# A change to a kernel

A Trainium2 kernel in raw Bass. Each change is traced through the code before it is run; then its result is given, and at the end why.

## The inputs

From the reference program:

~~~python
kernel_name = 'mk_adj_resnorm_d4_adj_r2_e2d566'
~~~

The reference program's inputs, by name, type and shape:

~~~text
x: float32 [4096, 128]
adj: float32 [4096, 4096]
L0_gnn_W_in: float32 [128, 128]
L0_gnn_W_out: float32 [128, 128]
L1_gnn_t: float32 [1]
L1_gnn_alpha: float32 [1]
L1_gnn_W: float32 [128, 128]
L1_gnn_b: float32 [128]
L2_gnn_W0: float32 [3, 128, 128]
L2_gnn_b0: float32 [128]
L2_gnn_W1: float32 [3, 128, 128]
L2_gnn_b1: float32 [128]
L3_gnn_beta1: float32 [1]
L3_gnn_beta2: float32 [1]
~~~

## The kernel

This version passes the check below. Parts that the changes do not touch are left out, as marked.

~~~python
import concourse.bass as bass
from concourse import mybir
from contextlib import ExitStack
def build_gnn_stack(nc, x, adj, w_in, w_out, alpha, w1t, b1, w2a, b2a, w2b, b2b, beta1, beta2, out):
    fp32 = mybir.dt.float32
    fp32r = mybir.dt.float32r
    ALU = mybir.AluOpType
    ACT = mybir.ActivationFunctionType
    AX = mybir.AxisListType
    P = 128
    N, D = x.shape
    NT = N // P
    Q = 32
    NA = P // Q
    RANGE = N // NA
    CH = 512
    NCH = N // CH
    TPC = CH // P
    GR = CH // Q
    NQ = 4
    QC = RANGE // NQ
    NU = 2 * NQ
    SETS = QC // Q // 2
    FR = 4
    TR = 4
    OC = N // 2
    OT = 2
    NO = NT // OT
    EPS = 1e-5
    NEG = -1e9
    LEAK = 0.3
    NORM_MIN2 = 1e-24
    KINDS = ["in", "l1", "cheb1", "cheb2", "cheb1", "cheb2f"]
    AGG_DVE = [1, 3, 5]
    X_PASSES = [0, 1, 3, 5]
    LN_PASSES = [0, 1, 5]
    ELU_PASSES = [3, 5]
    FOLD_PASSES = [0, 1, 2, 3, 4]
    def nth(passes, p, k):
        return NCH * passes.index(p) + k
    ctx = ExitStack()
    with ctx:
        def sb(name, shape, dt=fp32):
            return ctx.enter_context(nc.sbuf_tensor(name, shape, dt))
        def sem(name):
            return ctx.enter_context(nc.semaphore(name))
        sc = sb("sc", [P, 3])
        ident = sb("ident", [P, P])
# ... lines 49 to 54 left out
        rn = sb("rn", [P, TPC])
        ring = sb("ring", [P, FR, GR * QC])
        with ExitStack() as passes_ctx:
            def sb_a(name, shape, dt=fp32):
                return passes_ctx.enter_context(nc.sbuf_tensor(name, shape, dt))
# ... lines 60 to 84 left out
        PT2 = 2 * P
# ... lines 86 to 91 left out
        o_s = sb("o_s", [P, PT2])
        hr = sb("hr", [P, 2, D])
        hy = sb("hy", [P, 2, D])
        hz = sb("hz", [P, 2, D])
# ... lines 96 to 99 left out
        q_l = sb("q_l", [P, 2, P], fp32r)
        mx = sb("mx", [P, 2, 4])
        nmx = sb("nmx", [P, 4])
        esum = sb("esum", [P, NT])
        rsum = sb("rsum", [P, 2])
        x3_d = nc.dram_tensor("x3_d", [N, D], fp32, kind="Internal").ap()
        h_d = nc.dram_tensor("h_d", [N, D], fp32, kind="Internal").ap()
        hk_d = nc.dram_tensor("hk_d", [P, N], fp32, kind="Internal").ap()
        psum = ctx.enter_context(nc.psum_tensor("psum", [P, 8, CH], fp32))
# ... lines 109 to 113 left out
        loaded = [sem(f"loaded{i}") for i in range(FR)]
# ... lines 115 to 144 left out
        xt_done = sem("xt_done")
        s_ready = sem("s_ready")
        s_masked = sem("s_masked")
        masked = sem("masked")
        max_ready = sem("max_ready")
        exp_done = sem("exp_done")
        tp_done = sem("tp_done")
        ev_high = sem("ev_high")
        ev_low = sem("ev_low")
# ... lines 154 to 156 left out
        v_split = sem("v_split")
# ... lines 158 to 161 left out
        pv_done = sem("pv_done")
        o_staged = sem("o_staged")
        ot_ready = sem("ot_ready")
        h_done = sem("h_done")
        h_ready = sem("h_ready")
        hs_ready = sem("hs_ready")
        hss_ready = sem("hss_ready")
        hrn_ready = sem("hrn_ready")
        h_stored = sem("h_stored")
        hy_free = sem("hy_free")
        hns_ready = sem("hns_ready")
        hx_ready = sem("hx_ready")
        hk_ready = sem("hk_ready")
# ... lines 175 to 182 left out
        def pairs(eng, body):
            body(0, 0)
            body(1, 1)
            with eng.Fori(1, NCH // 2) as m:
                body(m * 2, 0)
                body(m * 2 + 1, 1)
        def before(passes, p, k):
            whole = NCH * len([q for q in passes if q < p])
            return whole + k if p in passes else whole
        def wait_apart(eng, semaphore, value):
            eng.wait_ge(semaphore, value)
            eng.sem_inc(carried, 1)
        def wait_some(eng, semaphore, value):
            if not (isinstance(value, int) and value <= 0):
                eng.wait_ge(semaphore, value)
        def attention(eng, step):
            for tt in range(4):
                step(0, tt, True, tt >= 2, False)
            with eng.Fori(1, NT // 4 - 1) as g:
                for tt in range(4):
                    step(g, tt, True, True, True)
            for tt in range(4):
                step(NT // 4 - 1, tt, True, True, True)
            for tt in range(4):
                step(NT // 4, tt, False, tt < 2, True)
        def next_tile(g, tt):
            return (g, tt + 1) if tt < 3 else (g + 1, 0)
        def pt_cut(w, tt):
            return (slice(None), slice(4 * w, 4 * w + 4), slice(tt % 2 * P, (tt % 2 + 1) * P))
        def row(ap):
            return ap.rearrange("p a d -> p (a d)")
        class Steps:
            def __init__(self, eng, semaphore, base):
                self.eng, self.semaphore, self.base, self.n = eng, semaphore, base, 0
            def inc(self, instruction):
                instruction.then_inc(self.semaphore, 1)
                self.n += 1
            def wait(self):
                self.eng.wait_ge(self.semaphore, self.base + self.n)
        block = ctx.enter_context(nc.Block())
        @block.sync
        def _(sp):
            for sweep in range(2):
                for n in range(NO):
                    sp.wait_ge(o_pe, sweep * NO + n + 1)
                    sp.wait_ge(o_act, sweep * (OT * NO) + OT * (n + 1))
                    sp.wait_ge(o_dve, sweep * NO + n + 1)
                    src = adj[n * OT * P:(n + 1) * OT * P, sweep * OC:(sweep + 1) * OC]
                    sp.dma_start(ring[:, n % FR, :].rearrange("p (t c) -> p t c", t=OT),
                                 src.rearrange("(t p) c -> p t c", p=P)).then_inc(loaded[n % FR], 16)
            sp.wait_ge(o_pe, 2 * NO + FR)
            sp.wait_ge(o_act, OT * (2 * NO + FR))
            sp.wait_ge(o_dve, 2 * NO + FR)
            for p in range(6):
                with sp.Fori(0, NCH) as k:
                    for h in range(NQ):
                        wait_apart(sp, transposed, k * (2 * NQ) + (2 * NQ * NCH * p + 2 * h + 2))
                        for a in range(NA):
                            c0 = RANGE * a + QC * h
                            src = adj[bass.ds(k * CH, CH), c0:c0 + QC]
                            dst = ring[Q * a:Q * (a + 1), h, :].rearrange("p (g c) -> p g c", c=QC)
                            sp.dma_start(dst, src.rearrange("(g q) c -> q g c", q=Q)).then_inc(loaded[h], 16)
            sp.wait_ge(transposed, 2 * NQ * NCH * 6 + 2 * FR)
            for layer in range(2):
                if layer == 1:
                    sp.wait_ge(pv_done, NT // 2)
                    sp.wait_ge(hk_stored, 16 * (NT // 2))
                    sp.dma_start(xt[:, :], hk_d).then_inc(h_loaded[0], 16)
                    sp.wait_ge(h_stored, 16 * (NT // 2))
                    sp.dma_start(xn[:, :, :], h_d.rearrange("(t p) d -> p t d", p=P)).then_inc(h_loaded[1], 16)
                with sp.Fori(0, NT // 4) as g:
                    for tt in range(4):
                        wait_apart(sp, tp_done, g * 32 + (8 * NT * layer + 8 * tt + 8))
                        sp.dma_start(ring[:, tt, :], adj[bass.ds(g * 4 * P + tt * P, P), :])\
                          .then_inc(loaded[tt], 16)
        N_CONSTS = 11
        LOADS_O = 2 * NO // FR * 16
        LOADS_P = LOADS_O + 6 * NCH * NA * 16
        @block.tensor
        def _(pe):
            pe.sem_inc(o_pe, FR)
# ... lines 264 to 268 left out
            pe.wait_ge(consts, 16 * N_CONSTS)
            pe.wait_ge(x_in, 16 * (1 + NA))
            pe.wait_ge(ident_ready, 4)
            with pe.Fori(0, 2) as sweep:
                pe.wait_ge(o_res, sweep + 1)
                for n in range(NO):
                    pe.wait_ge(loaded[n % FR], sweep * (LOADS_O // 2) + 16 * (n // FR + 1))
                    tile = ring[:, n % FR, :].rearrange("p (t c) -> p t c", t=OT)
                    for t in range(OT):
# ... lines 278 to 295 left out
                def multiply(k, parity, u):
                    pe.wait_ge(transposed, NU * NCH * p + k * NU + u + 1 + 2 * FR)
                    for s in range(SETS):
                        b = u * SETS + s
                        last = nc.tensor.matmul(psum[:, parity, :], xf[:, p % 2, b, :], tring[:, u % TR, s, :],
                                                start=(b == 0), stop=(b == NT - 1))
                    last.then_inc(mm_done, 1)
# ... lines 303 to 335 left out
                def chunk(k, parity):
                    first = isinstance(k, int) and k == 0
                    for u in range(NU):
                        multiply(k, parity, u)
                        if u == 1 and not first:
                            rows(k - 1)
                    if not first:
                        columns(k - 1)
# ... lines 344 to 346 left out
            for layer in range(2):
                R0 = NT * layer
                G0 = NT // 2 * layer
                pe.wait_ge(k_split, 4 * (layer + 1))
                def product(block, last_of_all=False):
                    for u in range(4 * block, 4 * block + 4):
                        for v, probs in ((v_h, pt_h), (v_h, pt_l), (v_l, pt_h)):
                            last = nc.tensor.matmul(psum[:, 6, 0:PT2], v[:, u, :], probs[:, u, :],
                                                    start=(u == 0 and v is v_h and probs is pt_h),
                                                    stop=(u == NT - 1 and v is v_l))
                    if last_of_all:
                        last.then_inc(pv_done, 1)
                def step(g, tt, scores, back, ends):
                    if scores:
                        pe.wait_ge(ql_ready, g * 4 + (R0 + tt + 1))
                    for q in range(4):
                        if scores:
                            pe.wait_ge(s_masked, g * 16 + (4 * (R0 + tt) + q + 1))
                            slot = tt % 2
                            for weights, parts in ((q_h, (k_h, k_l)), (q_l, (k_h,))):
                                for c in range(2):
                                    j = (2 * q + c) * CH
                                    for part in parts:
                                        last = nc.tensor.matmul(psum[:, 2 * (q % 2) + c, :], weights[:, slot, :],
                                                                part[:, j:j + CH],
                                                                start=(weights is q_h and part is k_h),
                                                                stop=(weights is q_l), skip_group_check=True)
                            last.then_inc(s_ready, 1)
                        if back and q == 0:
                            pe.wait_ge(exp_done, g * 4 + (R0 + tt - 1))
                        for w in (2 * q, 2 * q + 1):
                            if ends and tt % 2 == 0 and w < 4:
                                pe.wait_ge(ev_low, g * 32 + (8 * (R0 + tt - 3) + w + 4 + 1 + 2))
                                product(w + 4, last_of_all=(w == 3))
                            if back:
                                pe.wait_ge(ev_low, g * 32 + (8 * (R0 + tt - 2) + w + 1))
                                for i in range(4):
                                    u = 4 * w + i
                                    last = nc.tensor.transpose(psum[:, 4 + w % 2, i * P:(i + 1) * P],
                                                               ring[:, (tt - 2) % 4, u * P:(u + 1) * P], ident[:, :])
                                last.then_inc(tp_done, 1)
                            if back and tt % 2 and w >= 4:
                                if w == 4:
                                    pe.wait_ge(v_split, 2 * (layer + 1))
                                pe.wait_ge(ev_low, g * 32 + (8 * (R0 + tt - 2) + w - 4 + 1 + 2))
                                product(w - 4)
                    if ends and tt % 2 == 0:
                        G = g * 2 + (tt // 2 - 2)
                        pe.wait_ge(o_staged, G + (G0 + 1))
                        if layer == 0:
                            pe.wait_ge(hk_ready, G + 1)
                        else:
                            pe.wait_ge(h_ready, G + G0)
                        for t in range(2):
                            last = nc.tensor.transpose(psum[:, 7, t * P:(t + 1) * P],
                                                       o_s[:, t * P:(t + 1) * P], ident[:, :])
                        last.then_inc(ot_ready, 1)
                    if ends and tt % 2 and layer == 0:
                        pe.wait_ge(hns_ready, g * 2 + (tt // 2 - 1))
                        for t in range(2):
                            last = nc.tensor.transpose(psum[:, 7, PT2 + t * P:PT2 + (t + 1) * P],
                                                       hz[:, t, :], ident[:, :])
                        last.then_inc(hx_ready, 1)
                attention(pe, step)
        SWEEP_STEPS = NO * OT + 4
        POST_STEPS = {"in": 2, "l1": 3, "cheb1": 0, "cheb2": 1, "cheb2f": 6}
        H_STEPS = (2, 5)
        @block.vector
        def _(ve):
            ve.sem_inc(o_dve, FR)
# ... lines 417 to 420 left out
            ve.sem_inc(ev_low, 2)
            ve.wait_ge(x_in, 16 * (1 + NA))
            ve.wait_ge(consts, 16 * N_CONSTS)
            deg_c = psum[:, 4, 0:NT // 2]
            with ve.Fori(0, 2) as sweep:
                steps = Steps(ve, dve_step, sweep * SWEEP_STEPS)
                acc = psum[:, 4:8, :].rearrange("p b c -> p (b c)")
                for n in range(NO):
                    ve.wait_ge(loaded[n % FR], sweep * (LOADS_O // 2) + 16 * (n // FR + 1))
                    tile = ring[:, n % FR, :].rearrange("p (t c) -> p t c", t=OT)
                    for t in range(OT):
                        if n + t == 0:
                            ins = nc.vector.tensor_copy(acc, tile[:, t, :])
                        else:
                            steps.wait()
                            ins = nc.vector.tensor_tensor(acc, acc, tile[:, t, :], ALU.add)
                        steps.inc(ins)
                    steps.wait()
                    ve.sem_inc(o_dve, 1)
                ve.wait_ge(o_mm, sweep + 2)
# ... lines 441 to 483 left out
            def moments(steps, src, tiles):
                for t in range(tiles):
                    last = nc.vector.bn_stats(stats[:, t, :], src[:, t, :])
                steps.inc(last)
                wait_apart(ve, steps.semaphore, steps.base + steps.n)
                for t in range(tiles):
                    last = nc.vector.bn_aggr(mv[:, t, :], stats[:, t, :])
                steps.inc(last)
                steps.wait()
                nc.vector.tensor_scalar(var_s[:, 0:tiles], mv[:, 0:tiles, 1], EPS, None, ALU.add).then_inc(var_ready, 1)
# ... lines 494 to 496 left out
                def transpose(k, u):
                    if u % 2 == 0:
                        ve.wait_ge(loaded[u // 2], LOADS_O + 16 * NA * (NCH * p + 1) + k * (16 * NA))
                    ve.wait_ge(mm_done, NU * NCH * p + k * NU + u + 1)
                    src = ring[:, u // 2, :].rearrange("p (g b q) -> p g b q", g=GR, q=Q)
                    src = src[:, :, u % 2 * SETS:(u % 2 + 1) * SETS, :]
                    dst = tring[:, u % TR].rearrange("p b (g q) -> p g b q", q=Q)
                    nc.vector.transpose(dst, src).then_inc(transposed, 1)
# ... lines 505 to 519 left out
                def ys_free(k):
                    wait_some(ve, xn_copied, before(LN_PASSES, p, k))
                    wait_some(ve, folded, before(FOLD_PASSES, p, k) * (16 * NA))
                    wait_some(ve, x_ready, before(X_PASSES, p, k))
                    if p == 5:
                        wait_some(ve, x3_stored, k * 16)
                def layernorm(k, p_index, src):
                    ve.wait_ge(rstd_ready, k + (p_index + 1))
                    for t in range(TPC):
                        last = nc.vector.tensor_scalar(ys[:, t, :], src[:, t, :], mv[:, t, 0:1], rstd[:, t:t + 1],
                                                       ALU.subtract, ALU.mult)
                    last.then_inc(ys_ready, 1)
# ... lines 532 to 615 left out
                def chunk(k, parity):
                    first = isinstance(k, int) and k == 0
                    for u in range(NU):
                        transpose(k, u)
                        if u == 1 and not first:
                            aggregate(k - 1, 1 - parity)
                        if 3 <= u <= 6 and not first:
                            epilogue(k - 1, u - 3)
# ... lines 624 to 632 left out
            for layer in range(2):
                R0 = NT * layer
                G0 = NT // 2 * layer
                def mask(g, tt):
                    ve.wait_ge(loaded[tt], LOADS_P + 16 * (NT // 4 * layer + 1) + g * 16)
                    nc.vector.tensor_scalar(ring[:, tt, :], ring[:, tt, :], 0.0, NEG, ALU.is_le, ALU.mult)\
                      .then_inc(masked, 1)
                def query_low(g, tt):
                    ve.wait_ge(qh_ready, g * 4 + (R0 + tt + 1))
                    nc.vector.tensor_tensor(q_l[:, tt % 2, :], q_f[:, 1, :], q_h[:, tt % 2, :].bitcast(fp32),
                                            ALU.subtract).then_inc(ql_ready, 1)
                def values_low(part):
                    ve.wait_ge(v_high, 2 * layer + part + 1)
                    half = slice(part * (NT // 2), (part + 1) * (NT // 2))
                    nc.vector.tensor_tensor(v_l[:, half, :], xn[:, half, :], v_h[:, half, :].bitcast(fp32),
                                            ALU.subtract).then_inc(v_split, 1)
                def finish(g, tt):
                    G = g * 2 + (tt // 2 - 2)
                    steps = Steps(ve, h_done, G * H_STEPS[layer] + h_base)
                    ve.wait_ge(ot_ready, G + (G0 + 2))
                    steps.inc(nc.vector.reciprocal(rsum[:, :], esum[:, bass.ds(G * 2, 2)]))
                    steps.wait()
                    for t in range(2):
                        last = nc.vector.tensor_scalar(hr[:, t, :], psum[:, 7, t * D:(t + 1) * D],
                                                       rsum[:, t:t + 1], None, ALU.mult)
                    last.then_inc(h_ready, 1)
                    ve.wait_ge(h_ready, G + (G0 + 1))
                    if layer == 0:
                        ve.wait_ge(hy_free, G + 1)
                        nc.vector.scalar_tensor_tensor(hy[:, :, :], hr[:, :, :], LEAK, hr[:, :, :],
                                                       ALU.mult, ALU.max).then_inc(hs_ready, 1)
                        ve.wait_ge(hs_ready, G + 1)
                        for t in range(2):
                            last = nc.vector.tensor_tensor_reduce(out=hr[:, t, :], in0=hy[:, t, :], in1=hy[:, t, :],
                                                                  scale=1.0, scalar=0.0, op0=ALU.mult, op1=ALU.add,
                                                                  accum_out=ss[:, t:t + 1])
                        steps.inc(last)
                        steps.wait()
                        nc.vector.tensor_scalar(ss[:, 0:2], ss[:, 0:2], NORM_MIN2, None, ALU.max)\
                          .then_inc(hss_ready, 1)
                        ve.wait_ge(hrn_ready, G + 1)
                        for t in range(2):
                            last = nc.vector.tensor_scalar(hz[:, t, :], hy[:, t, :], rn[:, t:t + 1], None, ALU.mult)
                        last.then_inc(hns_ready, 1)
                    else:
                        steps.inc(nc.vector.scalar_tensor_tensor(hy[:, :, :], hr[:, :, :], LEAK, hr[:, :, :],
                                                                 ALU.mult, ALU.max))
                        steps.wait()
                        ve.wait_ge(x3_loaded, G * 16 + 16)
                        steps.inc(nc.vector.tensor_tensor(hy[:, :, :], hy[:, :, :], x3_s[:, :, :], ALU.add))
                        steps.wait()
                        moments(steps, hy, 2)
                        ve.wait_ge(rstd_ready, G + (3 * NCH + 1))
                        ve.wait_ge(out_free, G + 1)
                        for t in range(2):
                            last = nc.vector.tensor_scalar(hz[:, t, :], hy[:, t, :], mv[:, t, 0:1], rstd[:, t:t + 1],
                                                           ALU.subtract, ALU.mult)
                        last.then_inc(out_ready, 1)
                    assert steps.n == H_STEPS[layer], steps.n
                def step(g, tt, scores, back, ends):
                    last_tile = isinstance(g, int) and g * 4 + tt == NT - 1
                    if scores:
                        ve.wait_ge(masked, g * 4 + (R0 + tt + 1))
                    for q in range(4):
                        if scores:
                            wait_apart(ve, s_ready, g * 16 + (4 * (R0 + tt) + q + 1))
                            b = 2 * (q % 2)
                            part = ring[:, tt, q * 2 * CH:(q + 1) * 2 * CH]
                            nc.vector.tensor_tensor_reduce(
                                out=part, in0=psum[:, b:b + 2, :].rearrange("p b c -> p (b c)"), in1=part,
                                scale=1.0, scalar=-3e38, op0=ALU.add, op1=ALU.max,
                                accum_out=mx[:, tt % 2, q:q + 1]).then_inc(s_masked, 1)
                        if back:
                            for w in (2 * q, 2 * q + 1):
                                ve.wait_ge(ev_high, g * 32 + (8 * (R0 + tt - 2) + w + 1))
                                cut = pt_cut(w, tt)
                                nc.vector.tensor_tensor(pt_l[cut], psum[:, 4 + w % 2, :].rearrange(
                                    "p (u i) -> p u i", i=P), pt_h[cut].bitcast(fp32), ALU.subtract)\
                                  .then_inc(ev_low, 1)
                        if ends and tt % 2 and q == 1:
                            finish(g, tt)
                    if scores:
                        ve.wait_ge(s_masked, g * 16 + (4 * (R0 + tt) + 6))
                        nc.vector.tensor_reduce(out=nmx[:, tt:tt + 1], in_=mx[:, tt % 2, :], axis=AX.X, op=ALU.max,
                                                negate=True).then_inc(max_ready, 1)
                        if not last_tile:
                            query_low(*next_tile(g, tt))
                            mask(*next_tile(g, tt))
                    if isinstance(g, int) and g == 0 and tt < 2:
                        values_low(tt)
                for part in range(4):
                    cut = slice(part * (N // 4), (part + 1) * (N // 4))
                    ve.wait_ge(k_high, 4 * layer + part + 1)
                    nc.vector.tensor_tensor(k_l[:, cut], xt[:, cut], k_h[:, cut].bitcast(fp32), ALU.subtract)\
                      .then_inc(k_split, 1)
                query_low(0, 0)
                mask(0, 0)
                attention(ve, step)
                h_base += NT // 2 * H_STEPS[layer]
        @block.scalar
        def _(act):
# ... lines 734 to 751 left out
            with act.Fori(0, 2) as sweep:
                for n in range(NO):
                    act.wait_ge(loaded[n % FR], sweep * (LOADS_O // 2) + 16 * (n // FR + 1))
                    tile = ring[:, n % FR, :].rearrange("p (t c) -> p t c", t=OT)
                    for t in range(OT):
# ... lines 757 to 768 left out
            for p in range(6):
# ... lines 770 to 789 left out
                def elu(k):
                    if p in ELU_PASSES:
                        act.wait_ge(elu_in, k + (before(ELU_PASSES, p, 0) + 1))
                        nc.scalar.activation(ns[:, :, :], ns[:, :, :], ACT.Exp).then_inc(elu_out, 1)
                def columns(k):
                    if p in X_PASSES:
                        wait_apart(act, x_ready, k + (before(X_PASSES, p, 0) + 1))
                        nc.scalar.activation(xt[:, bass.ds(k * CH, CH)], psum[:, 3, :], ACT.Copy).then_inc(xt_done, 1)
                def chunk(k, parity):
                    stage(k, parity)
                    if not (isinstance(k, int) and k == 0):
                        columns(k - 1)
                    elu(k)
# ... lines 803 to 806 left out
            for layer in range(2):
# ... lines 808 to 811 left out
                for part in range(4):
                    cut = slice(part * (N // 4), (part + 1) * (N // 4))
                    nc.scalar.activation(k_h[:, cut], xt[:, cut], ACT.Copy).then_inc(k_high, 1)
                def query_high(g, tt):
                    act.wait_ge(q_made, g * 4 + (R0 + tt + 1))
                    nc.scalar.activation(q_h[:, tt % 2, :], q_f[:, 1, :], ACT.Copy).then_inc(qh_ready, 1)
                def step(g, tt, scores, back, ends):
                    last_tile = isinstance(g, int) and g * 4 + tt == NT - 1
                    G = g * 2 + (tt // 2 - 2)
                    for w in range(8):
                        if ends and tt % 2 == 0 and w == 4:
                            act.wait_ge(pv_done, G + (G0 + 1))
                            act.wait_ge(ot_ready, G + (G0 + 1))
                            nc.scalar.activation(o_s[:, :], psum[:, 6, 0:PT2], ACT.Copy).then_inc(o_staged, 1)
                        if w == 6 and scores and not last_tile:
                            query_high(*next_tile(g, tt))
                        if not back:
                            continue
                        if w == 0 and isinstance(g, int) and g == 0 and tt == 2:
                            act.wait_ge(v_split, 2 * (layer + 1))
                        act.wait_ge(tp_done, g * 32 + (8 * (R0 + tt - 2) + w + 1 + 8 * FR))
                        nc.scalar.activation(pt_h[pt_cut(w, tt)], psum[:, 4 + w % 2, :].rearrange(
                            "p (u i) -> p u i", i=P), ACT.Copy).then_inc(ev_high, 1)
                    if ends and tt % 2 and layer == 0:
                        act.wait_ge(hk_free, G + 1)
                        act.wait_ge(hx_ready, G + 1)
                        nc.scalar.activation(hk[:, :], psum[:, 7, PT2:2 * PT2], ACT.Copy).then_inc(hk_ready, 1)
                    if scores:
                        act.wait_ge(max_ready, g * 4 + (R0 + tt + 1))
                        nc.scalar.activation(ring[:, tt, :], ring[:, tt, :], ACT.Exp, bias=nmx[:, tt:tt + 1],
                                             accum_out=esum[:, bass.ds(g * 4 + tt, 1)]).then_inc(exp_done, 1)
                query_high(0, 0)
                if layer == 1:
                    act.wait_ge(h_loaded[1], 16)
                for part in range(2):
                    half = slice(part * (NT // 2), (part + 1) * (NT // 2))
                    nc.scalar.activation(v_h[:, half, :], xn[:, half, :], ACT.Copy).then_inc(v_high, 1)
                attention(act, step)
        @block.gpsimd
        def _(pool):
            nc.gpsimd.memset(ones[:, :], 1.0).then_inc(ident_ready, 1)
            nc.gpsimd.memset(mhalf[:, :], -0.5).then_inc(ident_ready, 1)
            nc.gpsimd.memset(ident[:, :], 0.0).then_inc(ident_ready, 1)
            pool.wait_ge(ident_ready, 3)
            nc.gpsimd.affine_select(out=ident[:, :], in_=ident[:, :], compare_op=ALU.not_equal, fill=1.0,
# ... lines 857 to 883 left out
            for layer in range(2):
                R0 = NT * layer
                def query(g, tt):
                    if not (layer == 0 and isinstance(g, int) and g * 4 + tt == 0):
                        pool.wait_ge(ql_ready, g * 4 + (R0 + tt))
                    cut = bass.ds(g * (4 * P) + tt * P, P)
                    nc.gpsimd.tensor_tensor(q_f[:, 0, :], k_h[:, cut].bitcast(fp32), k_l[:, cut].bitcast(fp32),
                                            ALU.add).then_inc(q_raw, 1)
                    wait_apart(pool, q_raw, g * 4 + (R0 + tt + 1))
                    nc.gpsimd.tensor_scalar(q_f[:, 1, :], q_f[:, 0, :], sc[:, 1 + layer:2 + layer], None, ALU.mult)\
                      .then_inc(q_made, 1)
                def x3_rows(G):
                    return bass.ds(G * PT2, PT2)
                def step(g, tt, scores, back, ends):
                    G = g * 2 + (tt // 2 - 2)
                    if scores and not (isinstance(g, int) and g * 4 + tt == NT - 1):
                        query(*next_tile(g, tt))
                    if ends and tt % 2 and layer == 0:
                        wait_apart(pool, hs_ready, G + 1)
                        pool.dma_start(h_d[x3_rows(G), :].rearrange("(t p) d -> p t d", p=P), hy[:, :, :])\
                          .then_inc(h_stored, 16)
                        pool.wait_ge(hss_ready, G + 1)
                        nc.gpsimd.tensor_tensor(rn[:, 0:2], ss[:, 0:2], mhalf[:, 0:2], ALU.pow).then_inc(hrn_ready, 1)
                        wait_apart(pool, hk_ready, G + 2)
                        pool.dma_start(hk_d[:, x3_rows(G)], hk[:, :]).then_inc(hk_stored, 16)
                        pool.wait_ge(h_stored, G * 16 + 16)
                        pool.sem_inc(hy_free, 1)
                        pool.wait_ge(hk_stored, G * 16 + 16)
                        pool.sem_inc(hk_free, 1)
                    if ends and tt % 2 and layer == 1:
                        pool.wait_ge(var_ready, G + (3 * NCH + 1))
                        nc.gpsimd.tensor_tensor(rstd[:, 0:2], var_s[:, 0:2], mhalf[:, 0:2], ALU.pow)\
                          .then_inc(rstd_ready, 1)
                        wait_apart(pool, out_ready, G + 1)
                        pool.dma_start(out[x3_rows(G), :].rearrange("(t p) d -> p t d", p=P), hz[:, :, :])\
                          .then_inc(out_done, 16)
                        if not (isinstance(g, int) and g * 2 + tt // 2 - 2 == NT // 2 - 1):
                            pool.dma_start(x3_s[:, :, :], x3_d[x3_rows(G + 1), :].rearrange("(t p) d -> p t d", p=P))\
                              .then_inc(x3_loaded, 16)
                        pool.wait_ge(out_done, G * 16 + 16)
                        pool.sem_inc(out_free, 1)
# ... lines 925 to 933 left out
_INS = ["x", "adj", "L0_gnn_W_in", "L0_gnn_W_out", "L1_gnn_alpha", "L1_gnn_W", "L1_gnn_b",
        "L2_gnn_W0", "L2_gnn_b0", "L2_gnn_W1", "L2_gnn_b1", "L3_gnn_beta1", "L3_gnn_beta2"]
def kernel(**inputs):
# ... lines 937 to 942 left out
    for name in _INS:
# ... lines 944 to 948 left out
        args.append(nc.dram_tensor(f"in_{name}_dram", a.shape, mybir.dt.from_np(a.dtype),
                                   kind="ExternalInput").ap())
    out = nc.dram_tensor("out_dram", (4096, 128), mybir.dt.float32, kind="ExternalOutput").ap()
# ... lines 952 to 955 left out
~~~

## The check

Each version is built for the chip and then run in the instruction-level simulator with its race detector on. The run must end, and the outputs must be finite and agree with the reference within bounds. A version can fail by a data race, a semaphore race, a deadlock, NaN or inf, wrong values, a read of memory that it has not written, or a refusal by the build. The simulator fills memory that was never written with NaN and refuses most reads of bytes that still belong to an earlier tile. The race detector takes semaphore waits and drains, with what follows from them, as order. Queue order serves between TensorE's matmuls and transposes, except in the row-tile case below; on another engine it does not order a compute instruction's write after an earlier compute instruction's read, whatever the distance. It also counts as data races, when nothing orders them, two engines on one PSUM bank and 32-partition quadrant, reads included; two matmuls from different row tiles of one tiling mode into one bank and quadrant; and two Pool instructions in which different Q7 cores both read or both write the same 16 partitions, the cores being counted from each operand's start partition. A wait on an engine's compute instruction covers its earlier compute instructions. Most reads of SBUF or PSUM bytes last written under another tensor's name are refused, padding included.

## Change 1, to the kernel above

~~~diff
--- before.py
+++ after.py
@@ -100,7 +100,7 @@
         q_l = sb("q_l", [P, 2, P], fp32r)
         mx = sb("mx", [P, 2, 4])
         nmx = sb("nmx", [P, 4])
-        esum = sb("esum", [P, NT])
+        esum = sb("esum", [P, NT, 4])
         rsum = sb("rsum", [P, 2])
         x3_d = nc.dram_tensor("x3_d", [N, D], fp32, kind="Internal").ap()
         h_d = nc.dram_tensor("h_d", [N, D], fp32, kind="Internal").ap()
@@ -145,6 +145,7 @@
         xt_done = sem("xt_done")
         s_ready = sem("s_ready")
         s_masked = sem("s_masked")
+        a_loaded = [[sem(f"a_loaded{i}_{q}") for q in range(4)] for i in range(2)]
         masked = sem("masked")
         max_ready = sem("max_ready")
         exp_done = sem("exp_done")
@@ -252,12 +253,13 @@
                     sp.dma_start(xn[:, :, :], h_d.rearrange("(t p) d -> p t d", p=P)).then_inc(h_loaded[1], 16)
                 with sp.Fori(0, NT // 4) as g:
                     for tt in range(4):
-                        wait_apart(sp, tp_done, g * 32 + (8 * NT * layer + 8 * tt + 8))
-                        sp.dma_start(ring[:, tt, :], adj[bass.ds(g * 4 * P + tt * P, P), :])\
-                          .then_inc(loaded[tt], 16)
+                        for q in range(4):
+                            wait_apart(sp, tp_done, g * 32 + (8 * NT * layer + 8 * tt + 2 * q + 2))
+                            cut = slice(q * 2 * CH, (q + 1) * 2 * CH)
+                            sp.dma_start(ring[:, tt, cut], adj[bass.ds(g * 4 * P + tt * P, P), cut])\
+                              .then_inc(a_loaded[tt % 2][q], 16)
         N_CONSTS = 11
         LOADS_O = 2 * NO // FR * 16
-        LOADS_P = LOADS_O + 6 * NCH * NA * 16
         @block.tensor
         def _(pe):
             pe.sem_inc(o_pe, FR)
@@ -348,13 +350,14 @@
                 R0 = NT * layer
                 G0 = NT // 2 * layer
                 pe.wait_ge(k_split, 4 * (layer + 1))
-                def product(block, last_of_all=False):
+                BLOCKS = ({0: 3, 2: 4, 4: 5, 6: 6, 7: 7}, {2: 0, 4: 1, 6: 2})
+                def product(block):
                     for u in range(4 * block, 4 * block + 4):
                         for v, probs in ((v_h, pt_h), (v_h, pt_l), (v_l, pt_h)):
                             last = nc.tensor.matmul(psum[:, 6, 0:PT2], v[:, u, :], probs[:, u, :],
                                                     start=(u == 0 and v is v_h and probs is pt_h),
                                                     stop=(u == NT - 1 and v is v_l))
-                    if last_of_all:
+                    if block == 7:
                         last.then_inc(pv_done, 1)
                 def step(g, tt, scores, back, ends):
                     if scores:
@@ -373,11 +376,15 @@
                                                                 stop=(weights is q_l), skip_group_check=True)
                             last.then_inc(s_ready, 1)
                         if back and q == 0:
-                            pe.wait_ge(exp_done, g * 4 + (R0 + tt - 1))
+                            pe.wait_ge(exp_done, g * 16 + 4 * (R0 + tt - 1))
                         for w in (2 * q, 2 * q + 1):
-                            if ends and tt % 2 == 0 and w < 4:
-                                pe.wait_ge(ev_low, g * 32 + (8 * (R0 + tt - 3) + w + 4 + 1 + 2))
-                                product(w + 4, last_of_all=(w == 3))
+                            if w in BLOCKS[tt % 2] and (ends if tt % 2 == 0 else back):
+                                block = BLOCKS[tt % 2][w]
+                                if block == 0 and isinstance(g, int) and g == 0:
+                                    pe.wait_ge(v_split, 2 * (layer + 1))
+                                tile_2 = R0 + tt - (2 if tt % 2 else 3)
+                                pe.wait_ge(ev_low, g * 32 + (8 * tile_2 + block + 1 + 2))
+                                product(block)
                             if back:
                                 pe.wait_ge(ev_low, g * 32 + (8 * (R0 + tt - 2) + w + 1))
                                 for i in range(4):
@@ -385,22 +392,17 @@
                                     last = nc.tensor.transpose(psum[:, 4 + w % 2, i * P:(i + 1) * P],
                                                                ring[:, (tt - 2) % 4, u * P:(u + 1) * P], ident[:, :])
                                 last.then_inc(tp_done, 1)
-                            if back and tt % 2 and w >= 4:
-                                if w == 4:
-                                    pe.wait_ge(v_split, 2 * (layer + 1))
-                                pe.wait_ge(ev_low, g * 32 + (8 * (R0 + tt - 2) + w - 4 + 1 + 2))
-                                product(w - 4)
-                    if ends and tt % 2 == 0:
-                        G = g * 2 + (tt // 2 - 2)
-                        pe.wait_ge(o_staged, G + (G0 + 1))
-                        if layer == 0:
-                            pe.wait_ge(hk_ready, G + 1)
-                        else:
-                            pe.wait_ge(h_ready, G + G0)
-                        for t in range(2):
-                            last = nc.tensor.transpose(psum[:, 7, t * P:(t + 1) * P],
-                                                       o_s[:, t * P:(t + 1) * P], ident[:, :])
-                        last.then_inc(ot_ready, 1)
+                            if ends and tt % 2 and w == 1:
+                                G = g * 2 + (tt // 2 - 2)
+                                pe.wait_ge(o_staged, G + (G0 + 1))
+                                if layer == 0:
+                                    pe.wait_ge(hk_ready, G + 1)
+                                else:
+                                    pe.wait_ge(h_ready, G + G0)
+                                for t in range(2):
+                                    last = nc.tensor.transpose(psum[:, 7, t * P:(t + 1) * P],
+                                                               o_s[:, t * P:(t + 1) * P], ident[:, :])
+                                last.then_inc(ot_ready, 1)
                     if ends and tt % 2 and layer == 0:
                         pe.wait_ge(hns_ready, g * 2 + (tt // 2 - 1))
                         for t in range(2):
@@ -410,7 +412,7 @@
                 attention(pe, step)
         SWEEP_STEPS = NO * OT + 4
         POST_STEPS = {"in": 2, "l1": 3, "cheb1": 0, "cheb2": 1, "cheb2f": 6}
-        H_STEPS = (2, 5)
+        H_STEPS = (3, 6)
         @block.vector
         def _(ve):
             ve.sem_inc(o_dve, FR)
@@ -633,10 +635,10 @@
             for layer in range(2):
                 R0 = NT * layer
                 G0 = NT // 2 * layer
-                def mask(g, tt):
-                    ve.wait_ge(loaded[tt], LOADS_P + 16 * (NT // 4 * layer + 1) + g * 16)
-                    nc.vector.tensor_scalar(ring[:, tt, :], ring[:, tt, :], 0.0, NEG, ALU.is_le, ALU.mult)\
-                      .then_inc(masked, 1)
+                def mask(g, tt, q):
+                    ve.wait_ge(a_loaded[tt % 2][q], g * 32 + 16 * (NT // 2 * layer + tt // 2 + 1))
+                    part = ring[:, tt, q * 2 * CH:(q + 1) * 2 * CH]
+                    nc.vector.tensor_scalar(part, part, 0.0, NEG, ALU.is_le, ALU.mult).then_inc(masked, 1)
                 def query_low(g, tt):
                     ve.wait_ge(qh_ready, g * 4 + (R0 + tt + 1))
                     nc.vector.tensor_tensor(q_l[:, tt % 2, :], q_f[:, 1, :], q_h[:, tt % 2, :].bitcast(fp32),
@@ -646,11 +648,14 @@
                     half = slice(part * (NT // 2), (part + 1) * (NT // 2))
                     nc.vector.tensor_tensor(v_l[:, half, :], xn[:, half, :], v_h[:, half, :].bitcast(fp32),
                                             ALU.subtract).then_inc(v_split, 1)
-                def finish(g, tt):
+                def finish_rows(g, tt):
                     G = g * 2 + (tt // 2 - 2)
                     steps = Steps(ve, h_done, G * H_STEPS[layer] + h_base)
-                    ve.wait_ge(ot_ready, G + (G0 + 2))
-                    steps.inc(nc.vector.reciprocal(rsum[:, :], esum[:, bass.ds(G * 2, 2)]))
+                    wait_apart(ve, ot_ready, G + (G0 + 2))
+                    steps.inc(nc.vector.tensor_reduce(out=rsum[:, :], in_=esum[:, bass.ds(G * 2, 2), :],
+                                                      axis=AX.X, op=ALU.add))
+                    steps.wait()
+                    steps.inc(nc.vector.reciprocal(rsum[:, :], rsum[:, :]))
                     steps.wait()
                     for t in range(2):
                         last = nc.vector.tensor_scalar(hr[:, t, :], psum[:, 7, t * D:(t + 1) * D],
@@ -670,10 +675,6 @@
                         steps.wait()
                         nc.vector.tensor_scalar(ss[:, 0:2], ss[:, 0:2], NORM_MIN2, None, ALU.max)\
                           .then_inc(hss_ready, 1)
-                        ve.wait_ge(hrn_ready, G + 1)
-                        for t in range(2):
-                            last = nc.vector.tensor_scalar(hz[:, t, :], hy[:, t, :], rn[:, t:t + 1], None, ALU.mult)
-                        last.then_inc(hns_ready, 1)
                     else:
                         steps.inc(nc.vector.scalar_tensor_tensor(hy[:, :, :], hr[:, :, :], LEAK, hr[:, :, :],
                                                                  ALU.mult, ALU.max))
@@ -682,17 +683,25 @@
                         steps.inc(nc.vector.tensor_tensor(hy[:, :, :], hy[:, :, :], x3_s[:, :, :], ALU.add))
                         steps.wait()
                         moments(steps, hy, 2)
+                    assert steps.n == H_STEPS[layer], steps.n
+                def finish_norm(g, tt):
+                    G = g * 2 + (tt // 2 - 2)
+                    if layer == 0:
+                        ve.wait_ge(hrn_ready, G + 1)
+                        for t in range(2):
+                            last = nc.vector.tensor_scalar(hz[:, t, :], hy[:, t, :], rn[:, t:t + 1], None, ALU.mult)
+                        last.then_inc(hns_ready, 1)
+                    else:
                         ve.wait_ge(rstd_ready, G + (3 * NCH + 1))
                         ve.wait_ge(out_free, G + 1)
                         for t in range(2):
                             last = nc.vector.tensor_scalar(hz[:, t, :], hy[:, t, :], mv[:, t, 0:1], rstd[:, t:t + 1],
                                                            ALU.subtract, ALU.mult)
                         last.then_inc(out_ready, 1)
-                    assert steps.n == H_STEPS[layer], steps.n
                 def step(g, tt, scores, back, ends):
-                    last_tile = isinstance(g, int) and g * 4 + tt == NT - 1
+                    more = scores and not (isinstance(g, int) and g * 4 + tt == NT - 1)
                     if scores:
-                        ve.wait_ge(masked, g * 4 + (R0 + tt + 1))
+                        ve.wait_ge(masked, g * 16 + 4 * (R0 + tt + 1))
                     for q in range(4):
                         if scores:
                             wait_apart(ve, s_ready, g * 16 + (4 * (R0 + tt) + q + 1))
@@ -702,6 +711,10 @@
                                 out=part, in0=psum[:, b:b + 2, :].rearrange("p b c -> p (b c)"), in1=part,
                                 scale=1.0, scalar=-3e38, op0=ALU.add, op1=ALU.max,
                                 accum_out=mx[:, tt % 2, q:q + 1]).then_inc(s_masked, 1)
+                        if scores and q == 3:
+                            ve.wait_ge(s_masked, g * 16 + (4 * (R0 + tt) + 6))
+                            nc.vector.tensor_reduce(out=nmx[:, tt:tt + 1], in_=mx[:, tt % 2, :], axis=AX.X,
+                                                    op=ALU.max, negate=True).then_inc(max_ready, 1)
                         if back:
                             for w in (2 * q, 2 * q + 1):
                                 ve.wait_ge(ev_high, g * 32 + (8 * (R0 + tt - 2) + w + 1))
@@ -709,15 +722,14 @@
                                 nc.vector.tensor_tensor(pt_l[cut], psum[:, 4 + w % 2, :].rearrange(
                                     "p (u i) -> p u i", i=P), pt_h[cut].bitcast(fp32), ALU.subtract)\
                                   .then_inc(ev_low, 1)
+                        if more:
+                            mask(*next_tile(g, tt), q)
+                            if q == 1:
+                                query_low(*next_tile(g, tt))
                         if ends and tt % 2 and q == 1:
-                            finish(g, tt)
-                    if scores:
-                        ve.wait_ge(s_masked, g * 16 + (4 * (R0 + tt) + 6))
-                        nc.vector.tensor_reduce(out=nmx[:, tt:tt + 1], in_=mx[:, tt % 2, :], axis=AX.X, op=ALU.max,
-                                                negate=True).then_inc(max_ready, 1)
-                        if not last_tile:
-                            query_low(*next_tile(g, tt))
-                            mask(*next_tile(g, tt))
+                            finish_rows(g, tt)
+                        if ends and tt % 2 and q == 2:
+                            finish_norm(g, tt)
                     if isinstance(g, int) and g == 0 and tt < 2:
                         values_low(tt)
                 for part in range(4):
@@ -726,7 +738,8 @@
                     nc.vector.tensor_tensor(k_l[:, cut], xt[:, cut], k_h[:, cut].bitcast(fp32), ALU.subtract)\
                       .then_inc(k_split, 1)
                 query_low(0, 0)
-                mask(0, 0)
+                for q in range(4):
+                    mask(0, 0, q)
                 attention(ve, step)
                 h_base += NT // 2 * H_STEPS[layer]
         @block.scalar
@@ -816,14 +829,21 @@
                     act.wait_ge(q_made, g * 4 + (R0 + tt + 1))
                     nc.scalar.activation(q_h[:, tt % 2, :], q_f[:, 1, :], ACT.Copy).then_inc(qh_ready, 1)
                 def step(g, tt, scores, back, ends):
-                    last_tile = isinstance(g, int) and g * 4 + tt == NT - 1
+                    more = scores and not (isinstance(g, int) and g * 4 + tt == NT - 1)
+                    exp = scores and not (isinstance(g, int) and g * 4 + tt == 0) or tt == 0
+                    exp = exp and not (isinstance(g, int) and g * 4 + tt == 0)
                     G = g * 2 + (tt // 2 - 2)
                     for w in range(8):
-                        if ends and tt % 2 == 0 and w == 4:
-                            act.wait_ge(pv_done, G + (G0 + 1))
-                            act.wait_ge(ot_ready, G + (G0 + 1))
-                            nc.scalar.activation(o_s[:, :], psum[:, 6, 0:PT2], ACT.Copy).then_inc(o_staged, 1)
-                        if w == 6 and scores and not last_tile:
+                        if exp and w % 2 == 0:
+                            q = w // 2
+                            if q == 0:
+                                act.wait_ge(max_ready, g * 4 + (R0 + tt))
+                            slot = (tt - 1) % 4
+                            part = ring[:, slot, q * 2 * CH:(q + 1) * 2 * CH]
+                            nc.scalar.activation(part, part, ACT.Exp, bias=nmx[:, slot:slot + 1],
+                                                 accum_out=row(esum[:, bass.ds(g * 4 + (tt - 1), 1), q:q + 1]))\
+                              .then_inc(exp_done, 1)
+                        if w == 2 and more:
                             query_high(*next_tile(g, tt))
                         if not back:
                             continue
@@ -832,14 +852,14 @@
                         act.wait_ge(tp_done, g * 32 + (8 * (R0 + tt - 2) + w + 1 + 8 * FR))
                         nc.scalar.activation(pt_h[pt_cut(w, tt)], psum[:, 4 + w % 2, :].rearrange(
                             "p (u i) -> p u i", i=P), ACT.Copy).then_inc(ev_high, 1)
+                    if ends and tt % 2 == 0:
+                        act.wait_ge(pv_done, G + (G0 + 1))
+                        act.wait_ge(ot_ready, G + (G0 + 1))
+                        nc.scalar.activation(o_s[:, :], psum[:, 6, 0:PT2], ACT.Copy).then_inc(o_staged, 1)
                     if ends and tt % 2 and layer == 0:
                         act.wait_ge(hk_free, G + 1)
                         act.wait_ge(hx_ready, G + 1)
                         nc.scalar.activation(hk[:, :], psum[:, 7, PT2:2 * PT2], ACT.Copy).then_inc(hk_ready, 1)
-                    if scores:
-                        act.wait_ge(max_ready, g * 4 + (R0 + tt + 1))
-                        nc.scalar.activation(ring[:, tt, :], ring[:, tt, :], ACT.Exp, bias=nmx[:, tt:tt + 1],
-                                             accum_out=esum[:, bass.ds(g * 4 + tt, 1)]).then_inc(exp_done, 1)
                 query_high(0, 0)
                 if layer == 1:
                     act.wait_ge(h_loaded[1], 16)
~~~

### Trace

1. Hunks in order.
 - `esum` becomes [P, NT, 4].
 - New `a_loaded[2][4]` semaphores, indexed by tile parity and quarter.
 - SP issues four quarter loads per tile, each gated by `tp_done`; `LOADS_P` goes.
 - PE: the `BLOCKS` schedule for `product` (bank 6), `exp_done` counted in fours, the `o_s` transposes (bank 7) moved to odd steps at w == 1.
 - `H_STEPS` becomes (3, 6).
 - DVE: `mask` per quarter, `finish` split into `finish_rows` and `finish_norm`, `nmx` made inside q == 3, `query_low` at q == 1.
 - ACT: Exp per quarter, one step later; `query_high` at w == 2; the `o_s` copy after the w loop.

2. Sizes. N=4096, NT=32, CH=512; `ring` has four slots of 4096 fp32. A quarter is 1024 columns, which matches two CH of scores and transposes w = 2q, 2q+1 (512 columns each). `esum` grows by 384 bytes per partition. `row(esum[:, ds, q:q+1])` gives [P, 1].

3. `exp_done`. PE at step t = 4g+tt waits for `g * 16 + 4 * (R0 + tt - 1)` = 4(t-1), which is tiles 0..t-2 complete. ACT does Exp of tile t-1 in step t, so tile t-2 is done in step t-1. At (0,0) `exp` is False; at (8,0), `tt == 0` makes it True and tile 31 is covered; at (8,1) it is False. That gives 128 increments per layer. Closed.

4. Does ACT's Exp precede its inputs? It waits for `max_ready` ≥ R0+t, the maximum of tile t-1, made by DVE at q == 3 of step t-1 after all four reductions. `nmx` slot reuse: DVE's write for tile t+4 follows `s_ready` from PE, which by then has waited for `exp_done` of tile t. Closed by that chain.

5. Products. Odd steps run blocks 0, 1, 2 at w = 2, 4, 6; the next even step runs 3..7 at w = 0, 2, 4, 6, 7. Pair (0,1): blocks 0..2 in (0,3), 3..7 in (1,0). Last pair (30,31): (8,1), then (8,2), whose block 7 asks for 8*31+10 = 258 = 256 plus the initial 2. Could ACT overwrite `pt_h` half 0 of a block before its product? Blocks 4, 5, 6, 7 precede the transposes of the same w in the even step, and `tp_done` sits on a later PE instruction. Closed.

6. Bank 6 restart: block 0 with `start` is at odd w = 2, after PE's `o_staged` wait at w == 1 in steps with `ends`. At (0,3) of layer 1 the last such wait was at (8,3) of layer 0. Bank 7: PE waits for `hk_ready` G+1 or `h_ready`, so earlier readers are finished. Closed.

7. Query buffers. `query_high` at w == 2 writes slot (t+1)%2 of `q_h`, last read by scores of tile t-1. ACT's `max_ready` wait at w == 0 covers them. For q_l, DVE has already waited for `s_ready` of tile t. At (0,0) of layer 1, slot 1 was last read by tile 31, covered by (8,0) of layer 0. Closed.

8. Finish steps. Layer 0: reduce, reciprocal, sum of squares = 3. Layer 1: reduce, reciprocal, leak, add, two in `moments` = 6. `finish_rows` at q == 1 needs `ot_ready` from PE at w == 1 of the same step, fed by `o_staged` at the end of the previous ACT step. `finish_norm` needs `hrn_ready`, which Pool gives after `hss_ready`. No circular wait appears.

9. `a_loaded`. Tile t uses `a_loaded[tt % 2][q]`, so tiles t and t+2 share a semaphore while occupying different ring slots. Counts: tile t waits for 16*(t//2+1) in layer 0, with 256 more in layer 1; totals agree. Question: can both loads be in flight together?

10. Middle trip. The load of t+2, quarter q, waits for the transposes of tile t-2, in PE step t. PE at quarter q of step t first waits for `s_masked` ≥ 4t+q+1; with the initial 2 this means 4t+q-1 reductions. For q = 0, that includes tile t-1's quarter 2, issued after `mask(t, 0)`. For q = 3, it includes tile t's quarter 1, after `mask(t, 3)`. So mask's wait for tile t precedes the load of t+2. The steady state closes.

11. First trips of layer 1. SP passes `pv_done` ≥ NT // 2, met by the last product in (8,2), after every layer 0 transpose counted in `tp_done`. `tp_done` is then 32 + 256 = 288, the 32 shown by ACT's `8 * FR` offset. The gates for g=0 are `256 + 8 * tt + 2 * q + 2`: tile 0 asks 258..264, tile 2 asks 274..280, tile 3 at most 288. All are already met, so SP issues sixteen quarter loads with nothing holding any of them.

12. Consequently tile 0 and tile 2 both raise `a_loaded[0][q]` from 256 with both in flight, and tiles 1 and 3 do the same on `a_loaded[1][q]`. DVE's `mask(0, 0, q)` waits for `g * 32 + 16 * (NT // 2 * layer + tt // 2 + 1)` = 272. Sixteen increments drawn partly from tile 2 meet it. The Trainium skill's DMA page says exactly this: a DMA counts sixteen independently finishing engines, and two DMAs in flight on one semaphore let a wait pass before the earlier has landed. Does the SP queue order them? The same page says no order holds among engines, so it does not.

13. Layer 0 start: the initial 32 likewise meets the gates of tiles 0..3 (2 up to 32). The line making that increment is left out, but the old first load, waiting for 8 before any transpose, and ACT's +32 require it. The same overlap therefore occurs on the first attention tiles. The removed code used `loaded[tt]`, one semaphore per slot, where the next load of a slot waited for that slot's transposes.

14. Weighing. Schedules, product order, query slots and the finish split close. The parity semaphores do not: at the head of each layer two ungated loads feed one semaphore, with a wait at an intermediate value. It holds on every schedule, since no wait separates the issues. The direct form is a wait that different increments can meet; stale ring data read by `mask` is the consequence. A semaphore race is forecast.

Verdict before the run: it fails with a semaphore race (chance of passing: 8 in 100).

### Result

The version failed with a semaphore race.

~~~text
SemaphoreRace: DVE (I-8412) waits for semaphore $137 a_loaded0_0 >= 16, which can be met by SP (I-845) (incremented it to 16) and also by SP (I-921) (incremented it to 32): on hardware the wait may pass after either.
~~~

## Trying a fix

Step 13 found this, in layer 0: `a_loaded0_0` ($137) is `a_loaded[0][0]`, raised to 16 by SP I-845 and to 32 by I-921, likely tiles 0 and 2; I-8412 is DVE's wait in `mask` for 16. One semaphore per slot and quarter cures both layers and parities.

~~~diff
--- before.py
+++ after.py
@@ -146,5 +146,5 @@
         s_ready = sem("s_ready")
         s_masked = sem("s_masked")
-        a_loaded = [[sem(f"a_loaded{i}_{q}") for q in range(4)] for i in range(2)]
+        a_loaded = [[sem(f"a_loaded{i}_{q}") for q in range(4)] for i in range(4)]
         masked = sem("masked")
         max_ready = sem("max_ready")
@@ -258,5 +258,5 @@
                             cut = slice(q * 2 * CH, (q + 1) * 2 * CH)
                             sp.dma_start(ring[:, tt, cut], adj[bass.ds(g * 4 * P + tt * P, P), cut])\
-                              .then_inc(a_loaded[tt % 2][q], 16)
+                              .then_inc(a_loaded[tt][q], 16)
         N_CONSTS = 11
         LOADS_O = 2 * NO // FR * 16
@@ -637,5 +637,5 @@
                 G0 = NT // 2 * layer
                 def mask(g, tt, q):
-                    ve.wait_ge(a_loaded[tt % 2][q], g * 32 + 16 * (NT // 2 * layer + tt // 2 + 1))
+                    ve.wait_ge(a_loaded[tt][q], g * 16 + 16 * (NT // 4 * layer + 1))
                     part = ring[:, tt, q * 2 * CH:(q + 1) * 2 * CH]
                     nc.vector.tensor_scalar(part, part, 0.0, NEG, ALU.is_le, ALU.mult).then_inc(masked, 1)
~~~

Each semaphore now receives 16 per trip, 128 per layer, matching `mask`. The next load on it waits through `tp_done` for the slot's transposes, which follow Exp and hence `mask`; layer 1 starts after `pv_done`. Eight more semaphores are needed; $137 suggests room below 256, though left-out lines hide the total. The remaining risk is a fault in the rescheduled products or finish that the early stop hid; their printed chains close. Chance of passing: 86 in 100.

The patched version passed the check.

The run confirms that the semaphore race is gone and that no fault shows behind it, in the check alone; the patched version was not run on a chip. The patch cures the fault: each semaphore serves one slot and quarter, with no added wait. It gives up only sharing by parity, at eight more semaphores, and keeps the four ungated tiles' loads overlapping. The overlap of tiles 0 and 2 rests on the left-out initial increment of `tp_done`. No other printed place needs mending.

## Why change 1 failed

A wait on a shared DMA semaphore identifies a load only if every increment that it does not count is ordered after the wait, or after the increments that it counts. Here the change gave tiles 0 and 2, and tiles 1 and 3, one semaphore for each quarter, and neither order holds between their first loads. Before the change, `loaded[tt]` gave each slot its own semaphore, and a slot's next load waited for that slot's transposes, which follow its mask.

A chip could be harmed too: two DMAs in flight can fill the count together, and the mask could then read stale ring data (not run).

The trace in hindsight. The forecast was right. Steps 11 to 13 decided it. Step 10 rightly closed the steady state. Step 13 inferred the initial 32, whose line is left out, from the old first load's wait for 8 and ACT's `+ 8 * FR`; the message confirms an overlap in layer 0. Step 11's layer 1 case is not named by the message. The patched version keeps the schedules that steps 3 to 8 closed, and its pass shows no fault in them under the check.

To carry over. When DMA loads into different slots are made to share a semaphore, check the first trips, where an initial credit frees every slot, for two loads in flight under a wait at an intermediate count.
